# Two-layer block with scan mixer, ternary and low-rank gated feed-forward

A Trainium2 kernel in raw Bass, and a series of changes to it. Each change is traced through the code, then its result is given.

The kernel carries 1024 tokens of width 512 through two layers, in two blocks of four 128-token tiles, with the running sum in the SBUF tensor `X`. One list, `order`, names every step, and each compute engine's program walks that list, emits its share of each step and hands over through semaphores. Weights arrive by DMA, many through the five-slot `stage`, and those that need precision are split into fp16 high and low parts, which `three_passes` multiplies for `U1`, `V1`, `U2`, `w` and `V2`; several SBUF regions hold one group of tensors early and another late through `overlay`. `place_psum` gives most products a PSUM bank and a turn: `full` counts finished products per bank, and `wait_bank` holds TensorE until the bank's previous tenant has been released. At the end the vector engine adds each tile's last product into `X` and counts `out_ready`, and the sync and scalar engines store the tiles.

## The inputs

The reference program's inputs, by name, type and shape:

~~~text
L0_attn_x: float32 [4, 256, 512]
L0_attn_Win: float32 [64, 512]
L0_attn_bin: float32 [64]
L0_attn_ln1_w: float32 [4, 64]
L0_attn_ln1_b: float32 [4, 64]
L0_attn_phz_re: float32 [4, 64]
L0_attn_phz_im: float32 [4, 64]
L0_attn_lc_re: float32 [4, 64]
L0_attn_lc_im: float32 [4, 64]
L0_attn_sc_lin: float32 [4, 64]
L0_attn_ln2_w: float32 [4, 64]
L0_attn_ln2_b: float32 [4, 64]
L0_attn_W1: float32 [4, 256, 64]
L0_attn_b1: float32 [4, 256]
L0_attn_W2: float32 [4, 64, 256]
L0_attn_b2: float32 [4, 64]
L0_attn_lnl_w: float32 [64]
L0_attn_lnl_b: float32 [64]
L0_attn_Wout: float32 [512, 64]
L0_attn_bout: float32 [512]
L0_ffn_gate_t: int32 [1792, 512]
L0_ffn_up_t: int32 [1792, 512]
L0_ffn_down_t: int32 [512, 1792]
L0_ffn_gate_s: float32 [1792]
L0_ffn_up_s: float32 [1792]
L0_ffn_down_s: float32 [512]
L1_attn_mask: int32 [512, 512]
L1_attn_weight: float32 [512, 512]
L1_attn_bias: float32 [512]
L1_ffn_U1: float32 [512, 128]
L1_ffn_V1: float32 [128, 2752]
L1_ffn_U2: float32 [1376, 128]
L1_ffn_V2: float32 [128, 512]
L1_ffn_b1: float32 [2752]
L1_ffn_b2: float32 [512]
~~~

## The kernel

This version passes the check below. Parts that the changes do not touch are left out, as marked.

~~~python
from contextlib import ExitStack
import concourse.bass as bass
from concourse import mybir
F32 = mybir.dt.float32
F16 = mybir.dt.float16
BF16 = mybir.dt.bfloat16
I32 = mybir.dt.int32
ALU = mybir.AluOpType
ACT = mybir.ActivationFunctionType
AX = mybir.AxisListType
P = 128
NTOK, D = 1024, 512
NBLK = 2
BT = NTOK // NBLK
TPB = BT // P
KT = D // P
SEQ = 256
SPB = BT // SEQ
DEPTH, DIM, DFF = 4, 64, 256
FH = DFF // P
FF = 1792
FT = FF // P
INTER, RANK = 1376, 128
IT = -(-INTER // P)
MB = 32
QUAD = 32
ROWPARTS = 3
HSCALE = DIM
EPS = 1e-5
FIRST_LOADS = 4
NSTAGE = 5
UNITS = 3
FIRST = 2
RING = 6
DPIECES = 4
EARLY = (("ident", P), ("sign", 1), ("gate_s", FT), ("up_s", FT), ("re", DEPTH), ("im", DEPTH),
# ... lines 37 to 39 left out
LATE = (("win", KT * DIM), ("w2", DEPTH * FH * DIM), ("twocentre", DIM), ("blockones", P))
def columns(parts):
    at, n = {}, 0
    for name, width in parts:
        at[name] = n
        n += width
    return at, n
EARLY_AT, N_EARLY = columns(EARLY)
LATE_AT, N_LATE = columns(LATE)
def chunks_of(total):
    return [(c, min(c + D, total)) for c in range(0, total, D)]
V1_CHUNKS = chunks_of(2 * INTER)
U2_CHUNKS = chunks_of(IT * RANK)
def dense_order():
    dense = []
    for b in range(NBLK):
        for f in range(FT):
            dense += [("gate", b, f), ("up", b, f)]
        for t in range(TPB):
            dense += [("down", b, t, q) for q in range(DPIECES)]
    dense.insert(U1_AT, ("u1", 0))
    dense += [("hidden", 0, i) for i in range(IT)]
    dense += [("attn", 0, 0), ("hidden_end", 0), ("attn", 0, 1), ("zcopy", 0), ("attn", 0, 2),
              ("out", 0, 0), ("out", 0, 1), ("attn", 0, 3), ("u1", 1), ("out", 0, 2), ("out", 0, 3)]
    hidden = [("hidden", 1, i) for i in range(IT)]
    dense += hidden[:2] + [("attn", 1, 0)] + hidden[2:]
    dense += [("attn", 1, 1), ("hidden_end", 1), ("attn", 1, 2), ("zcopy", 1), ("attn", 1, 3)]
    dense += [("out", 1, t) for t in range(TPB)]
    return dense
def chain(b):
    jobs = [[("win", b), ("ln", b)], [("scale", b)]]
    for l in range(DEPTH):
        jobs += [[("t1", b, l)], [("scan", b, l)], [("zhigh", b, l)], [("zlow", b, l)], [("z", b, l), ("ln", b)],
                 [("scale", b)], [("t3", b, l)], [("low", b, l)], [("w1", b, l)], [("wlow", b, l)],
                 [("w2", b, l), ("ln", b)], [("scale", b)]]
    return jobs + [[("tf", b)], [("low", b, DEPTH)], [("wo", b, 0), ("wo", b, 1)], [("wo", b, 2), ("wo", b, 3)]]
def norm_big(layer, b):
    return ([[("stats", layer, b, t)] for t in range(TPB)] + [[("root", layer, b, 0, TPB)]]
            + [[("norm", layer, b, t)] for t in range(TPB)])
def build_order():
    dense = dense_order()
    after = [[] for _ in dense]
    def place(slots, jobs):
        assert len(slots) == len(jobs)
        for at, job in zip(slots, jobs):
            after[int(at)].append((at, job))
# ... lines 86 to 116 left out
PROLOGUE = (("xt", 0), ("load", 1), ("seed", 0), ("stats", 0), ("root", 0), ("load", 0), ("stats", 1), ("stats", 2),
# ... lines 118 to 122 left out
ACT_NORMS = (3,)
FIRST_DVE = TPB - len(ACT_NORMS)
WORK = {"gate": 4096, "up": 4096, "first": 2048, "down": 1792, "xt": 1024, "yt": 1024, "t1": 1024, "t3": 1024,
        "tf": 1024, "win": 4400, "z": 800, "w1": 2048, "w2": 2600, "wo": 1024, "u1": 6144, "hidden": 4608,
        "hidden_end": 4608, "attn": 6144, "out": 1536}
DRAIN = 2800
EARLY_GROWTHS = 4
WARM = 15
ROOTN = 16
GROWTHS = SEQ.bit_length() - 1
LAG = 3
CODE_LOADS = (("gate", 2, 6), ("up", 2, 6), ("gate", 6, 14), ("up", 6, 14), ("down", 0, 7), ("down", 7, 14))
U1_AT = 85
LOAD_AT = (0, 0, 0, 5.9)
GROW_AT = (0, 0, 0, 1.5, 1.5, 1.5)
LN_AT = (1.9, 2.8, 3.3, 4.2, 6.4, 10.4, 10.8, 12.3, 13)
TABLE_AT = (7.6, 14.9, 24.8, 52.7)
XT_AT = (12.1, 12.4, 13.8, 14.7)
PREP_AT = (0.2, 0.6, 0.8, 0.8)
W1_AT = (15.2, 28.4)
W2_AT = (16.3,)
WOUT_AT = (23.9,)
XBIAS_AT = (18, 43.6)
MASK_AT = (40.7, 45.2, 58, 60.7, 76.7)
# ... lines 147 to 149 left out
CHAIN_AT = ((4.4, 7.4, 9.2, 9.2, 11.1, 11.7, 12.8, 13.6, 15.9, 16.2, 17.4, 18.8, 20, 22.4, 24.9, 24.9, 24.9, 27.2, 29.5, 31.5, 33, 34.5, 35.3, 35.5, 37.2, 40, 41.4, 42.6, 42.9, 42.9, 44.7, 45.9, 47, 47, 49.5, 49.8, 52.1, 53.1, 55.3, 55.3, 57.2, 57.4, 58.8, 60.2, 61.2, 61.2, 64.7, 65.1, 68.3, 68.3, 72.2, 73.7, 74.8, 74.8), (16.3, 18.4, 19.7, 20.6, 20.8, 21.2, 24.8, 26.5, 29.2, 29.3, 31.6, 32.7, 33.4, 34.7, 35.3, 37, 37.5, 38.4, 40, 40.8, 42.8, 42.8, 44.1, 44.1, 46, 48.8, 49.2, 49.7, 50.2, 50.4, 52.1, 53.4, 55.5, 55.7, 58.6, 58.6, 60.4, 62.8, 63, 64.5, 65.6, 65.6, 68.4, 70.6, 72.9, 73.8, 76.6, 76.8, 78, 79.6, 81, 81.6, 84.7, 84.7))
WMASK_AT = (73.4, 87.3, 87.3, 87.9)
W_AT = (83.9, 91.8, 92.2, 94.3)
LN1_AT = ((75.1, 77.7, 77.7, 78.2, 78.7, 80.8, 81.6, 81.6, 81.6, 82.6, 82.6, 82.8, 82.8), (86.7, 95.6, 96.7, 100.9, 101, 101.9, 101.9, 101.9, 103.2, 103.3, 104.8, 104.8, 105.1))
YBIAS_AT = ((102, 108.4, 108.8, 108.8), (111.6, 118.7, 120.2, 123.2))
V2_AT = (96.7,)
def place_psum(order):
# ... lines 157 to 160 left out
    def free_at(key):
        kind, b, *rest = (*key, 0)[:4] if len(key) > 1 else (*key, 0)
        last = {"t1": ("zlow", b, *rest[:1]), "t3": ("low", b, *rest[:1]), "tf": ("low", b, DEPTH),
                "w1": ("wlow", b, *rest[:1]), "attn": ("out", b, *rest[:1]),
                "down": ("down", b, *rest[:1], DPIECES - 1), "hgate": ("hidden", b, *rest[:1]), "xt": ("xl", b, *rest[:1]),
                "hup": ("hidden", b, *rest[:1])}.get(kind, key)
        return begins.get(last, 0) + WORK.get(last[0], 0) + DRAIN
    where, turns, free = {}, [0] * (RING + 2), [0] * RING
    def take(key, bank=None):
        if bank is None:
            bank = min(range(RING), key=lambda i: (free[i], i))
            free[bank] = free_at(key)
        turns[bank] += 1
        where[key] = (bank, turns[bank])
# ... lines 175 to 178 left out
    for step in order:
        kind = step[0]
        if kind in ("gate", "up") and step[1] == 0 and step[2] < FIRST:
            continue
        if kind == "xt" and step[1] == 0 and step[2] >= 2:
            take(step, RING + step[2] - 2)
        elif kind in ("xt", "yt", "t1", "t3", "tf", "wo", "maskones", "gate", "up", "u1"):
            take(step)
        elif kind == "down":
            if step[3] == 0:
                take(("down", *step[1:3]))
        elif kind == "w1":
            for half in range(FH):
                take((*step, half))
        elif kind == "hidden":
            take(("hgate", *step[1:]))
            take(("hup", *step[1:]))
        elif kind == "attn":
            take(step, RING + 1 if step[2] == 0 else None)
        elif kind == "hidden_end":
            take(("zsum", step[1]), RING)
    return where
def two_layers(nc: bass.Bass, x, gate, up, down, mask, weight, v1, u2, u1, v2, params, params2, wide64,
               rows, rows64, out):
    order = build_order()
    psum_at = place_psum(order)
    casts = [s[1:] for s in order if s[0] == "cast"]
    ternary = {e: [c for c in casts if c[0] in ("gate", "up") and e == "act"]
               for e in ("act", "dve")}
    general = [c for c in casts if c[0] in ("U1", "V1", "U2", "w", "V2")]
    small = [c for c in casts if c[0] in ("W1", "Wout")]
    source = {"gate": gate, "up": up, "down": down, "mask": mask, "w": weight}
    with ExitStack() as ctx:
        def sb(name, shape, dt=F32, at=ctx):
            return at.enter_context(nc.sbuf_tensor(name, shape, dt))
        def sem(name):
            return ctx.enter_context(nc.semaphore(name))
        def overlay(first, second):
            size = lambda group: sum(w * (2 if dt == F16 else 4) for _, w, dt in group)
            small, large = sorted((first, second), key=size)
            with ExitStack() as s:
                tiles = {n: s.enter_context(nc.sbuf_tensor(n, [P, w], dt)) for n, w, dt in small}
            tiles |= {n: ctx.enter_context(nc.sbuf_tensor(n, [P, w], dt)) for n, w, dt in large}
            return tiles
        X = sb("X", [P, NTOK // P, D])
        XN = sb("XN", [P, TPB, D])
        stage = sb("stage", [P, NSTAGE, D], I32)
        early, late = sb("early", [P, N_EARLY]), sb("late", [P, N_LATE])
        W1h, W1l = sb("W1h", [P, DEPTH * DFF], F16), sb("W1l", [P, DEPTH * DFF], F16)
        Wouth, Woutl = sb("Wouth", [P, D], F16), sb("Woutl", [P, D], F16)
        ones = sb("ones", [P, P], BF16)
        bc = sb("bc", [P, 2, D])
        rowp = sb("rowp", [P, DEPTH + 1, DIM], BF16)
        centre16 = sb("centre16", [P, DIM], F16)
        r0 = overlay([("xh0", KT * BT, F16), ("xl0", KT * BT, F16), ("winp", 2 * KT * DIM, F16),
                      ("w2p", 2 * DEPTH * FH * DIM, F16)],
                     [("yh0", KT * BT, F16), ("yl0", KT * BT, F16)])
        r5 = overlay([("xh1", KT * BT, F16), ("xl1", KT * BT, F16)], [("U2h", IT * RANK, F16)])
        r6 = overlay([(f"xs{b}", BT, F16) for b in range(NBLK)], [("ph", BT, F16)])
        xs = [r6[f"xs{b}"][:] for b in range(NBLK)]
        r1 = overlay([("gatew", FT * D, F16), ("upw", FT * D, F16)],
                     [("V1h", FT * D, F16), ("V1l", FT * D, F16)])
        r2 = overlay([("hidh", FT * BT, F16), ("hidl", FT * BT, F16)],
                     [("yh1", KT * BT, F16), ("yl1", KT * BT, F16),
                      ("acth", UNITS * BT, F16), ("actl", UNITS * BT, F16)])
        r3 = overlay([("downw", FT * D, F16)],
                     [("V2h", D, F16), ("V2l", D, F16), ("zh", BT, F16), ("zl", BT, F16),
                      ("bias", 2 * D, F32)])
        U2l = sb("U2l", [P, IT * RANK], F16)
        mini = []
        for b in range(NBLK):
            mini += [(f"lno{b}", TPB * P, F32), (f"sh{b}", BT, F16), (f"sl{b}", BT, F16),
                     (f"yffh{b}", FH * BT, F16), (f"yffl{b}", FH * BT, F16)]
        r4 = overlay(mini + [("rot", DEPTH * SEQ, F32), ("rot_t", 2 * SEQ, F32),
                             ("fine", DEPTH * 2 * (ROOTN + 1), F32), ("coarse", DEPTH * 2 * (ROOTN + 1), F32),
                             ("turned", 2 * DEPTH * ROOTN, F32), ("prod", DEPTH * 2 * ROOTN, F32)],
                     [("Wh", KT * D, F16), ("Wl", KT * D, F16)])
        U1h, U1l = sb("U1h", [P, KT * RANK], F16), sb("U1l", [P, KT * RANK], F16)
        silu = sb("silu", [P, UNITS, BT])
        hid = sb("hid", [P, UNITS, BT])
# ... lines 259 to 298 left out
        def col(name, i=0, n=1):
            tile, at = (early, EARLY_AT[name]) if name in EARLY_AT else (late, LATE_AT[name])
            return tile[:, at + i:at + i + n]
# ... lines 302 to 304 left out
        DOWN_S, BOUT = range(2)
        bias = tile(r3, "bias", 2)
        banks = [ctx.enter_context(nc.psum_tensor(f"bank{i}", [P, D], F32)) for i in range(RING + 2)]
# ... lines 308 to 334 left out
        eps_ready = sem("eps_ready")
        size_ready, rad_ready = sem("size_ready"), sem("rad_ready")
        tables_ready, table_ready = sem("tables_ready"), sem("table_ready")
        centre_ready = sem("centre_ready")
        scan_done = [sem(f"scan_done{b}") for b in range(NBLK)]
        scan_hi = [sem(f"scan_hi{b}") for b in range(NBLK)]
        ff_exact = [sem(f"ff_exact{b}") for b in range(NBLK)]
        p_hi, p_lo, z_hi, z_lo = sem("p_hi"), sem("p_lo"), sem("z_hi"), sem("z_lo")
        out_ready, out_done, last_done, x0_in = sem("out_ready"), sem("out_done"), sem("last_done"), sem("x0_in")
        down_read = sem("down_read")
        wo_added = [sem(f"wo_added{b}") for b in range(NBLK)]
        act_used = sem("act_used")
        low_ready = [sem(f"low_ready{b}") for b in range(NBLK)]
        first_act, offset_ready = sem("first_act"), sem("offset_ready")
        xn_act, nmr_ready, neg_ready = sem("xn_act"), sem("nmr_ready"), sem("neg_ready")
        row_ready, ones_ready = sem("row_ready"), sem("ones_ready")
        win_parted, w2_parted = sem("win_parted"), sem("w2_parted")
        sq_ready = [sem(f"sq_ready{b}") for b in range(NBLK)]
        var_ready = [sem(f"var_ready{i}") for i in range(NBLK + 1)]
        root_ready = [sem(f"root_ready{i}") for i in range(NBLK + 1)]
        def wait_full(eng, key):
            bank, turn = psum_at[key]
            eng.wait_ge(full[bank], turn)
        def released(key):
            kind, b, *rest = key if len(key) > 1 else (*key, 0)
            at = b * TPB + (rest[0] if rest else 0) + 1
            return {
                "xt": lambda: (xt_lo, at),
                "yt": lambda: (yt_lo, at),
                "t1": lambda: (z_ready[b], rest[0] + 1),
                "t3": lambda: (low_ready[b], rest[0] + 1),
                "tf": lambda: (low_ready[b], DEPTH + 1),
                "w1": lambda: (ff_ready[b], FH * rest[0] + rest[1] + 1),
                "wo": lambda: (wo_added[b], rest[0] + 1),
                "gate": lambda: (silu_ready, unit(b, rest[0]) + 1),
                "up": lambda: (hid_ready, unit(b, rest[0]) + 1),
                "down": lambda: (down_read, at),
                "maskones": lambda: (mask_on, 1),
                "u1": lambda: (p_lo, b + 1),
                "hgate": lambda: (silu_ready, unit1(b, rest[0]) + 1),
                "hup": lambda: (hid_ready, unit1(b, rest[0]) + 1),
                "zsum": lambda: (z_lo, b + 1),
                "attn": lambda: (out_ready, at),
            }[kind]()
        tenant = {v: k for k, v in psum_at.items()}
        def wait_bank(pe, key):
            bank, turn = psum_at[key]
            if turn > 1:
                pe.wait_ge(*released(tenant[bank, turn - 1]))
        def bank_of(key):
            return banks[psum_at[key][0]]
        def full_of(key):
            return full[psum_at[key][0]]
        def landed(eng, cast):
            n = casts.index(cast)
            eng.wait_ge(stage_in[n % NSTAGE], 16 * (n // NSTAGE + 1))
        def wait_codes(eng, *cast):
            for by in codes_ready:
                if cast in ternary[by]:
                    eng.wait_ge(codes_ready[by], ternary[by].index(cast) + 1)
            for i, (kind, first, end) in enumerate(CODE_LOADS):
                if kind == cast[0] and first <= cast[1] < end:
                    eng.wait_ge(codes_in[i], 16)
        def slot(cast):
            return casts.index(cast) % NSTAGE
        def chunk_range(kind, i):
            c0, c1 = {"V1": V1_CHUNKS, "U2": U2_CHUNKS}[kind][i] if kind in ("V1", "U2") else \
                (i * D, (i + 1) * D)
            return c0, c1
        def unit(b, f):
            return b * FT + f
        def unit1(b, i):
            return NBLK * FT + b * IT + i
        rows_of = lambda i: min(P, INTER - i * P)
        ln_count = 2 * DEPTH + 1
        def outer(eng, l, part, work):
            n = [P, ROOTN, ROOTN]
            dst = rot[:, l, :].rearrange("p (a c) -> p a c", a=ROOTN)
            tmp_ = rot_t[:, work, :].rearrange("p (a c) -> p a c", a=ROOTN)
            if part == 2:
                return eng.tensor_tensor(dst, dst, tmp_, ALU.add)
            return eng.tensor_tensor(tmp_ if part else dst, turned[:, part, l, :].unsqueeze(2).to_broadcast(n),
                                     fine[:, l, 0:ROOTN, part].unsqueeze(1).to_broadcast(n), ALU.mult)
        block = ctx.enter_context(nc.Block())
        @block.sync
        def _(sp):
            def load(n):
                kind, i = casts[n]
                if n >= NSTAGE:
                    before = casts[n - NSTAGE]
                    if before[0] in codes:
                        wait_codes(sp, *before)
                    elif before in general:
                        sp.wait_ge(part_lo, general.index(before) + 1)
                    elif before in small:
                        sp.wait_ge(small_lo, small.index(before) + 1)
                    else:
                        sp.wait_ge(masked, before[1] + 1)
                if kind in ("V1", "U2", "W1", "Wout"):
                    c0, c1 = chunk_range(kind, i)
                    at = DEPTH * DFF if kind == "Wout" else 0
                    src = {"V1": v1, "U2": u2}.get(kind, wide64)[:, at + c0:at + c1]
                elif kind in ("U1", "V2"):
                    src, c0, c1 = (u1 if kind == "U1" else v2), 0, D
                else:
                    src, c0, c1 = source[kind][i], 0, D
                dst = stage[:, n % NSTAGE, 0:c1 - c0]
                if kind not in ("gate", "up", "down", "mask"):
                    dst = dst.bitcast(F32)
                sp.dma_start(dst, src).then_inc(stage_in[n % NSTAGE], 16)
            sp.dma_start(X[:, 0, 0:D // 2], x[0][:, 0:D // 2]).then_inc(x_in[0], 16)
            for t in range(1, TPB):
                sp.dma_start(X[:, t, :], x[t]).then_inc(x_in[t], 16)
            for n in range(FIRST_LOADS):
                load(n)
            sp.dma_start(tmp[:, 0:(DEPTH + 1) * DIM], rows64[0].partition_broadcast(P)).then_inc(row64_in, 16)
            sp.dma_start(late[:], params2).then_inc(late_in, 16)
            for t in range(TPB, 2 * TPB):
                sp.dma_start(X[:, t, :], x[t]).then_inc(x_in[t], 16)
            sp.wait_ge(codes_in[0], 16)
            for n in range(FIRST_LOADS, NSTAGE):
                load(n)
            sp.dma_start(bc[:], rows[0:2].partition_broadcast(P)).then_inc(bc_in, 16)
            for n in range(NSTAGE, len(casts)):
                load(n)
            wait_full(sp, ("down", 1, TPB - 1))
            sp.dma_start(bias, rows[2:4].partition_broadcast(P)).then_inc(bias_in, 16)
            for t in range(NTOK // P):
                sp.wait_ge(out_ready, t + 1)
                c = slice(0, D // 2) if t == NTOK // P - 1 else slice(0, D)
                sp.dma_start(out[t][:, c], X[:, t, c]).then_inc(out_done, 16)
            sp.wait_ge(out_done, 16 * (NTOK // P))
            sp.wait_ge(last_done, 16)
        @block.tensor
        def _(pe):
            def transpose_tile(key, ready, count):
                wait_bank(pe, key)
                pe.wait_ge(ready, count)
                for k in range(KT):
                    mm = pe.transpose(bank_of(key)[:, k * P:(k + 1) * P],
                                      XN[:, key[2], k * P:(k + 1) * P], ident)
                mm.then_inc(full_of(key), 1)
            def three_passes(dst, lhs, rhs, first, last):
                pe.matmul(dst, lhs[0], rhs[0], start=first, stop=False)
                pe.matmul(dst, lhs[0], rhs[1], start=False, stop=False)
                return pe.matmul(dst, lhs[1], rhs[0], start=False, stop=last)
            def low_rank_down(b, i):
                n = unit1(b, i)
                pe.wait_ge(hid_lo, n + 1)
                if i == 0:
                    if b == 0:
                        pe.wait_ge(part_lo, general.index(("U2", 0)) + 1)
                        pe.wait_ge(ln_ready[0], ln_count)
                    else:
                        pe.wait_ge(z_lo, 1)
                if b == 0 and i * RANK // D > 0:
                    pe.wait_ge(part_lo, general.index(("U2", i * RANK // D)) + 1)
                K, c = rows_of(i), slice(i * RANK, (i + 1) * RANK)
                mm = three_passes(banks[RING][:], [w[0:K, c] for w in split["U2"]],
                                  [a[0:K, n % UNITS, :] for a in (acth, actl)], i == 0, i == IT - 1)
                return mm.then_inc(full[RING] if i == IT - 1 else act_used, 1)
            def add_row(b, i, first):
                n = ROWPARTS * QUAD
                pe.matmul(hrow[b], ones[0:n, :], rowp[0:n, i:i + 1, :].to_broadcast([n, TPB, DIM]),
                          start=first, stop=False, skip_group_check=True)
            def gate_up(key, c, f):
                kind, b = key[0:2]
                for k in range(KT):
                    w = codes[kind][:, f, k * P:(k + 1) * P]
                    pe.matmul(bank_of(key)[:, c], w, xh[b][:, k, c], start=(k == 0), stop=False)
                    mm = pe.matmul(bank_of(key)[:, c], w, xl[b][:, k, c], start=False, stop=(k == KT - 1))
                return mm
            def constants():
                pe.matmul(banks[0][:], ones[:], ones[:, 0:1].to_broadcast([P, D]), start=True, stop=True)
# ... lines 509 to 512 left out
            for step in order:
# ... lines 514 to 540 left out
                elif kind in ("t1", "t3", "tf"):
# ... lines 542 to 546 left out
                    for t in range(TPB):
                        mm = pe.transpose(bank_of(step)[0:n, t * P:(t + 1) * P], lno[b][:, t, 0:n], ident)
                    mm.then_inc(full_of(step), 1)
                elif kind == "z":
                    _, b, l = step
# ... lines 552 to 558 left out
                elif kind == "w1":
# ... lines 560 to 562 left out
                    for half in range(FH):
# ... lines 564 to 567 left out
                        pe.matmul(bank_of(key)[:], W1l[:, c], xs[b], start=False,
                                  stop=True).then_inc(full_of(key), 1)
                elif kind == "w2":
                    _, b, l = step
# ... lines 572 to 581 left out
                elif kind == "wo":
# ... lines 583 to 588 left out
                    pe.matmul(bank_of(step)[:], xs[b][:, c], Woutl[:], start=False,
                              stop=True).then_inc(full_of(step), 1)
                elif kind == "first":
                    _, t, f = step
                    pe.wait_ge(xt_lo, t + 1)
                    for kind in ("gate", "up"):
                        wait_codes(pe, kind, f)
                        mm = gate_up((kind, 0, f), slice(t * P, (t + 1) * P), f)
                        if t == TPB - 1:
                            mm.then_inc(full_of((kind, 0, f)), 1)
                elif kind in ("gate", "up") and (step[1] > 0 or step[2] >= FIRST):
                    _, b, f = step
                    wait_bank(pe, step)
                    wait_codes(pe, kind, f)
                    pe.wait_ge(xt_lo, TPB * (b + 1))
                    gate_up(step, slice(0, BT), f).then_inc(full_of(step), 1)
                elif kind == "down":
                    _, b, t, q = step
# ... lines 607 to 618 left out
                    if q == DPIECES - 1:
                        mm.then_inc(full_of(key), 1)
                elif kind == "maskones":
                    wait_bank(pe, step)
                    pe.wait_ge(masked, KT)
                    pe.matmul(bank_of(step)[:, 0:KT * D // MB], col("blockones", 0, P), msum[:],
                              start=True, stop=True).then_inc(full_of(step), 1)
                elif kind == "u1":
                    b = step[1]
# ... lines 628 to 630 left out
                    for k in range(KT):
                        c = slice(k * RANK, (k + 1) * RANK)
                        mm = three_passes(bank_of(step)[:], [w[:, c] for w in split["U1"]],
                                          [yh[b][:, k, :], yl[b][:, k, :]], k == 0, k == KT - 1)
                    mm.then_inc(full_of(step), 1)
                elif kind == "hidden":
                    _, b, i = step
# ... lines 638 to 641 left out
                    for key, off in ((("hgate", b, i), 0), (("hup", b, i), INTER)):
                        wait_bank(pe, key)
                        c = slice(off + i * P, off + i * P + rows_of(i))
                        three_passes(bank_of(key)[0:rows_of(i), :], [w[:, c] for w in split["V1"]],
                                     [ph, pl], True, True).then_inc(full_of(key), 1)
                    if i >= LAG:
                        low_rank_down(b, i - LAG)
                elif kind == "hidden_end":
                    b = step[1]
                    for i in range(IT - LAG, IT):
                        low_rank_down(b, i)
                elif kind == "attn":
                    _, b, t = step
                    wait_bank(pe, step)
                    if b == 0:
                        pe.wait_ge(part_lo, general.index(("w", KT - 1)) + 1)
                    if (b, t) == (0, 0):
                        pe.wait_ge(ln_ready[1], ln_count)
                    c = slice(t * P, (t + 1) * P)
                    for k in range(KT):
                        three_passes(bank_of(step)[:], [yh[b][:, k, c], yl[b][:, k, c]],
                                     [Wh[:, k, :], Wl[:, k, :]], k == 0, False)
                elif kind == "out":
                    _, b, t = step
                    pe.wait_ge(z_lo, b + 1)
                    pe.wait_ge(part_lo, general.index(("V2", 0)) + 1)
                    c = slice(t * P, (t + 1) * P)
                    key = ("attn", b, t)
                    three_passes(bank_of(key)[:], [zh[:, c], zl[:, c]], split["V2"],
                                 False, True).then_inc(full_of(key), 1)
        @block.scalar
        def _(act):
            def hidden_hi(n):
                act.wait_ge(hid_ready, n + 1)
                if n < NBLK * FT:
                    if n == FT:
                        wait_full(act, ("down", 0, TPB - 1))
                    act.activation(hidh[:, n % FT, :], hid[:, n % UNITS, :], ACT.Copy).then_inc(hid_hi, 1)
                else:
                    b, i = divmod(n - NBLK * FT, IT)
                    K = rows_of(i)
                    if i >= UNITS:
                        act.wait_ge(act_used, b * (IT - 1) + i - UNITS + 1)
                    act.activation(acth[0:K, n % UNITS, :], hid[0:K, n % UNITS, :],
                                   ACT.Copy).then_inc(hid_hi, 1)
# ... lines 687 to 692 left out
            for step in order:
# ... lines 694 to 727 left out
                elif kind == "yt":
                    _, b, t = step
                    wait_full(act, step)
                    src = bank_of(step)[:].rearrange("p (k n) -> p k n", k=KT)
                    act.activation(yh[b][:, :, t * P:(t + 1) * P], src, ACT.Copy).then_inc(yt_hi, 1)
                elif kind == "ln":
                    b = step[1]
# ... lines 735 to 780 left out
                elif kind == "hidden":
                    _, b, i = step
                    n = unit1(b, i)
                    K = rows_of(i)
# ... lines 785 to 787 left out
                                   bias=col("fb_gate", i)[0:K, :]).then_inc(silu_ready, 1)
                    if i >= 1:
                        hidden_hi(n - 1)
                elif kind == "hidden_end":
                    hidden_hi(unit1(step[1], IT - 1))
                elif kind == "zcopy":
                    wait_full(act, ("zsum", step[1]))
                    act.activation(zh, banks[RING][:], ACT.Copy).then_inc(z_hi, 1)
            last = NTOK // P - 1
            act.wait_ge(out_ready, last + 1)
            act.dma_start(out[last][:, D // 2:D], X[:, last, D // 2:D]).then_inc(last_done, 16)
        @block.vector
        def _(dve):
            counts = {}
            def emit(ins, signal=dve_chain, hold=True):
                counts[id(signal)] = counts.get(id(signal), 0) + 1
                ins.then_inc(signal, 1)
                if hold:
                    dve.wait_ge(signal, counts[id(signal)])
            def less_mean(rows, total, signal=dve_chain):
                emit(dve.tensor_reduce(total, rows, AX.X, ALU.add))
                emit(dve.scalar_tensor_tensor(out=rows, in0=rows, scalar=float(HSCALE),
                                              in1=total.unsqueeze(2).to_broadcast(list(rows.shape)),
                                              op0=ALU.mult, op1=ALU.subtract), signal)
            emit(dve.memset(ones[:], 1.0 / QUAD), ones_ready)
            mini_norms = [0] * NBLK
            for step in order:
# ... lines 815 to 833 left out
                elif kind == "norm":
                    _, layer, b, t = step
                    n = b * TPB + t
                    if (layer, b) == (0, 1) or ((layer, b) == (0, 0) and t in ACT_NORMS):
                        continue
                    dve.wait_ge(root_ready[NBLK], t + 1 if (layer, b) == (0, 0) else
                                TPB + layer * NBLK + b)
                    before = layer * NBLK + b - 1
                    if before >= 0:
                        wait_full(dve, ("yt" if before >= NBLK else "xt", before % NBLK, t))
                    emit(dve.tensor_scalar(XN[:, t, :], X[:, n, :], mv[:, t, 0:1], root[NBLK][:, t:t + 1],
                                           ALU.subtract, ALU.mult), xn_ready)
# ... lines 846 to 915 left out
                elif kind == "low":
                    b = step[1]
                    dve.wait_ge(y_ready[b], 2 * step[2] + 2 if step[2] < DEPTH else 2 * DEPTH + 1)
                    exact = bank_of(("t3", b, step[2]) if step[2] < DEPTH else ("tf", b))[0:DIM, :]
                    emit(dve.tensor_tensor(xs[b][DIM:P, :], exact, xs[b][0:DIM, :], ALU.subtract), low_ready[b])
# ... lines 921 to 924 left out
                elif kind == "wlow":
                    _, b, l = step
                    for half in range(FH):
                        dve.wait_ge(ff_exact[b], FH * l + half + 1)
                        emit(dve.tensor_tensor(yffl[b][:, half, :], bank_of(("w1", b, l, half))[:],
                                               yffh[b][:, half, :], ALU.subtract), ff_ready[b])
# ... lines 931 to 954 left out
                elif kind == "cast" and step[1:] not in ternary["act"]:
# ... lines 956 to 960 left out
                        emit(dve.tensor_copy(codes[what][:, i, :], src), codes_ready["dve"])
                    elif what == "mask":
                        nb = D // MB
                        emit(dve.tensor_reduce(msum[:, i * nb:(i + 1) * nb],
                                               src.rearrange("p (a n) -> p a n", n=MB), AX.X, ALU.add),
                             masked)
                    else:
                        src = src.bitcast(F32)
                        if what == "V1":
                            wait_full(dve, ("up", 1, i))
                        if what == "U2":
                            wait_full(dve, ("up", 1, FT - 1))
                        if what == "V2":
                            wait_full(dve, ("down", 1, TPB - 1))
                        if what == "w":
                            dve.wait_ge(w_masked, i + 1)
                        hi = split[what][0]
                        emit(dve.tensor_copy(hi[:, c0:c1], src), part_hi)
                elif kind == "maskones":
                    wait_full(dve, step)
                    emit(dve.tensor_scalar(m01[:], bank_of(step)[:, 0:KT * D // MB], 0.0, None,
                                           ALU.is_gt), mask_on)
                elif kind == "up":
                    _, b, f = step
                    n = unit(b, f)
# ... lines 986 to 1013 left out
                elif kind == "hidden":
                    _, b, i = step
                    n = unit1(b, i)
                    K = rows_of(i)
# ... lines 1018 to 1021 left out
                    emit(dve.scalar_tensor_tensor(out=hid[0:K, n % UNITS, :], in0=bank_of(key)[0:K, :],
                                                  scalar=col("fb_up", i)[0:K, :],
                                                  in1=silu[0:K, n % UNITS, :],
                                                  op0=ALU.add, op1=ALU.mult), hid_ready)
                elif kind == "zcopy":
                    dve.wait_ge(z_hi, step[1] + 1)
                    emit(dve.tensor_tensor(zl, banks[RING][:], zh, ALU.subtract), z_lo)
                elif kind == "out":
                    _, b, t = step
                    n = b * TPB + t
                    dve.wait_ge(y_biased, n + 1)
                    wait_full(dve, ("attn", b, t))
                    emit(dve.tensor_tensor(X[:, n, :], X[:, n, :], bank_of(("attn", b, t))[:],
                                           ALU.add), out_ready)
        @block.gpsimd
        def _(pool):
            done = [0]
            def link(ins):
                done[0] += 1
                ins.then_inc(pool_chain, 1)
                pool.wait_ge(pool_chain, done[0])
            link(pool.memset(powers[:, 0, :], -0.5))
            link(pool.memset(powers[:, 1, :], 0.5))
# ... lines 1045 to 1050 left out
            def inverse_root(i, t=0, n=TPB):
                rooted[i] += 1
                pool.wait_ge(var_ready[i], rooted[i])
                pool.tensor_tensor(root[i][:, t:t + n], var[i][:, t:t + n], powers[:, 0, t:t + n],
                                   ALU.pow).then_inc(root_ready[i], 1)
            for step in order:
# ... lines 1057 to 1104 left out
                elif kind == "load":
                    what, first, end = CODE_LOADS[step[1]]
                    pool.dma_start(codes[what][:, first:end, :],
                                   source[what][first:end].rearrange("f p d -> p f d")).then_inc(
                                       codes_in[step[1]], 16)
                elif kind == "root":
# ... lines 1111 to 1121 left out
                elif kind == "xbias":
# ... lines 1123 to 1128 left out
                    for t in range(TPB):
# ... lines 1130 to 1132 left out
                        pool.tensor_tensor(X[:, n, :], X[:, n, :], bc[:, BOUT, :],
                                           ALU.add).then_inc(x_biased, 1)
                elif kind == "ybias":
                    n = step[1] * TPB + step[2]
# ... lines 1137 to 1139 left out
                    pool.wait_ge(xn_ready, FIRST_DVE + n + 1)
                    pool.tensor_tensor(X[:, n, :], X[:, n, :], bias[:, 0, :], ALU.add).then_inc(y_biased, 1)
                elif kind == "up":
                    n = unit(step[1], step[2])
# ... lines 1144 to 1146 left out
                elif kind == "hidden":
                    n = unit1(step[1], step[2])
                    K = rows_of(step[2])
# ... lines 1150 to 1166 left out
def kernel(**inputs):
# ... lines 1168 to 1171 left out
    A = {k[8:]: v for k, v in a.items() if k.startswith("L0_attn_")}
    tern = {k[7:]: v for k, v in a.items() if k.startswith("L0_ffn_")}
    low = {k[7:]: v for k, v in a.items() if k.startswith("L1_ffn_")}
    def tiles(m, n):
        return np.ascontiguousarray(m.reshape(n, P).T)
    def both(m):
        return np.concatenate([m.T, m.T])
    def inter(m):
        padded = np.zeros(IT * P, m.dtype)
        padded[:INTER] = m
        return tiles(padded, IT)
# ... lines 1183 to 1202 left out
    def codes_in(m):
        return m.reshape(FT, P, KT, P).transpose(0, 3, 2, 1).reshape(FT, P, D)
    arrays = {
# ... lines 1206 to 1216 left out
        "wide64": np.tile(np.concatenate([A["W1"].transpose(2, 0, 1).reshape(DIM, DEPTH * DFF),
# ... lines 1218 to 1223 left out
    for name, value in arrays.items():
        value = np.ascontiguousarray(value)
        feeds[f"in_{name}"] = value
        args.append(nc.dram_tensor(f"in_{name}", value.shape, mybir.dt.from_np(value.dtype),
                                   kind="ExternalInput").ap())
    out = nc.dram_tensor("out_x", (NTOK // P, P, D), F32, kind="ExternalOutput").ap()
# ... lines 1230 to 1233 left out
~~~

## The check

Each version is built for the chip and then run in the instruction-level simulator with its race detector on. The run must end, and the outputs must be finite and agree with the reference within bounds. A version can fail by a data race (a PSUM bank conflict among them), a semaphore race, a deadlock, NaN or inf, wrong values, a read of memory that it has not written, or a refusal by the build. The simulator fills memory that was never written with NaN and refuses most reads of bytes that still belong to an earlier tile.

## Change 1, to the kernel above

~~~diff
--- before.py
+++ after.py
@@ -341,6 +341,7 @@
         ff_exact = [sem(f"ff_exact{b}") for b in range(NBLK)]
         p_hi, p_lo, z_hi, z_lo = sem("p_hi"), sem("p_lo"), sem("z_hi"), sem("z_lo")
         out_ready, out_done, last_done, x0_in = sem("out_ready"), sem("out_done"), sem("last_done"), sem("x0_in")
+        last_full, last_ready = sem("last_full"), sem("last_ready")
         down_read = sem("down_read")
         wo_added = [sem(f"wo_added{b}") for b in range(NBLK)]
         act_used = sem("act_used")
@@ -459,10 +460,11 @@
                 load(n)
             wait_full(sp, ("down", 1, TPB - 1))
             sp.dma_start(bias, rows[2:4].partition_broadcast(P)).then_inc(bias_in, 16)
-            for t in range(NTOK // P):
+            for t in range(NTOK // P - 1):
                 sp.wait_ge(out_ready, t + 1)
-                c = slice(0, D // 2) if t == NTOK // P - 1 else slice(0, D)
-                sp.dma_start(out[t][:, c], X[:, t, c]).then_inc(out_done, 16)
+                sp.dma_start(out[t], X[:, t, :]).then_inc(out_done, 16)
+            sp.wait_ge(last_ready, 1)
+            sp.dma_start(out[NTOK // P - 1][:, 0:D // 2], X[:, NTOK // P - 1, 0:D // 2]).then_inc(out_done, 16)
             sp.wait_ge(out_done, 16 * (NTOK // P))
             sp.wait_ge(last_done, 16)
         @block.tensor
@@ -474,10 +476,10 @@
                     mm = pe.transpose(bank_of(key)[:, k * P:(k + 1) * P],
                                       XN[:, key[2], k * P:(k + 1) * P], ident)
                 mm.then_inc(full_of(key), 1)
-            def three_passes(dst, lhs, rhs, first, last):
-                pe.matmul(dst, lhs[0], rhs[0], start=first, stop=False)
-                pe.matmul(dst, lhs[0], rhs[1], start=False, stop=False)
-                return pe.matmul(dst, lhs[1], rhs[0], start=False, stop=last)
+            def three_passes(dst, lhs, rhs, first, last, parts=False):
+                pe.matmul(dst, lhs[0], rhs[0], start=first, stop=False, skip_group_check=parts)
+                pe.matmul(dst, lhs[0], rhs[1], start=False, stop=False, skip_group_check=parts)
+                return pe.matmul(dst, lhs[1], rhs[0], start=False, stop=last, skip_group_check=parts)
             def low_rank_down(b, i):
                 n = unit1(b, i)
                 pe.wait_ge(hid_lo, n + 1)
@@ -660,15 +662,20 @@
                     c = slice(t * P, (t + 1) * P)
                     for k in range(KT):
                         three_passes(bank_of(step)[:], [yh[b][:, k, c], yl[b][:, k, c]],
-                                     [Wh[:, k, :], Wl[:, k, :]], k == 0, False)
+                                     [Wh[:, k, :], Wl[:, k, :]], k == 0, False, b * TPB + t == NTOK // P - 1)
                 elif kind == "out":
                     _, b, t = step
                     pe.wait_ge(z_lo, b + 1)
                     pe.wait_ge(part_lo, general.index(("V2", 0)) + 1)
                     c = slice(t * P, (t + 1) * P)
                     key = ("attn", b, t)
-                    three_passes(bank_of(key)[:], [zh[:, c], zl[:, c]], split["V2"],
-                                 False, True).then_inc(full_of(key), 1)
+                    if b * TPB + t < NTOK // P - 1:
+                        three_passes(bank_of(key)[:], [zh[:, c], zl[:, c]], split["V2"],
+                                     False, True).then_inc(full_of(key), 1)
+                        continue
+                    for half in (slice(0, D // 2), slice(D // 2, D)):
+                        three_passes(bank_of(key)[:, half], [zh[:, c], zl[:, c]], [w[:, half] for w in split["V2"]],
+                                     False, False, True).then_inc(last_full, 1)
         @block.scalar
         def _(act):
             def hidden_hi(n):
@@ -794,7 +801,7 @@
                     wait_full(act, ("zsum", step[1]))
                     act.activation(zh, banks[RING][:], ACT.Copy).then_inc(z_hi, 1)
             last = NTOK // P - 1
-            act.wait_ge(out_ready, last + 1)
+            act.wait_ge(last_ready, 2)
             act.dma_start(out[last][:, D // 2:D], X[:, last, D // 2:D]).then_inc(last_done, 16)
         @block.vector
         def _(dve):
@@ -1030,6 +1037,12 @@
                     _, b, t = step
                     n = b * TPB + t
                     dve.wait_ge(y_biased, n + 1)
+                    if n == NTOK // P - 1:
+                        for i, half in enumerate((slice(0, D // 2), slice(D // 2, D))):
+                            dve.wait_ge(last_full, i + 1)
+                            emit(dve.tensor_tensor(X[:, n, half], X[:, n, half], bank_of(("attn", b, t))[:, half],
+                                                   ALU.add), last_ready)
+                        continue
                     wait_full(dve, ("attn", b, t))
                     emit(dve.tensor_tensor(X[:, n, :], X[:, n, :], bank_of(("attn", b, t))[:],
                                            ALU.add), out_ready)
~~~

The change computes the last output tile's final product in two column halves of one PSUM bank, counted by `last_full`, and adds and stores each half separately under `last_ready`. Two things are to be checked: whether the vector engine's read of the first half never coincides with TensorE's writes to the same bank, and whether each half's accumulation is complete when `last_full` announces it.

For the last tile the `out` step issues six matmuls into `bank_of(key)`: three over columns 0 to 255, then three over columns 256 to 511. The third and the sixth each add 1 to `last_full`, and the loop over `half` has no wait between them. The vector engine's first add follows `dve.wait_ge(last_full, 1)` and reads columns 0 to 255 of the same bank. That count places it after the third matmul only; the fourth, fifth and sixth may write while it reads, on the same 128 partitions. The Trainium skill's page "PSUM — Partial Sum Buffer" states that two engines on one bank and quadrant collide even at disjoint columns. The first place does not hold.

The sums themselves are complete. The `attn` step has put twelve matmuls into all 512 columns beforehand, matmuls finish in program order, and each increment sits on a half's third pass. The second add, behind a count of 2, follows all six. The first add and the second half's writes remain an unordered pair on one bank.

Verdict: it fails with a data race.

Result: the version failed with a data race.

~~~text
PsumBankConflict: PSUM bank conflict (core 0): DVE READ(bank3) and the earlier PE WRITE(bank3) both use PSUM bank 3, partitions 0-31, and nothing orders them: the earlier instruction is PE instruction #1680 and engine DVE is only synchronized with PE instructions through #1677. Two engines may not access one 2048-byte PSUM bank within the same 32-partition quadrant at the same time, reads included and whether or not their bytes overlap (here partitions 0-127 on PE and 0-127 on DVE): the bank is one single-ported RAM per partition and the hardware does not arbitrate. On trn2 the NEFF runs to completion and NRT reports TRAINIUM_NC_ERROR_TYPE_PSUM_COLLISION (NRT_EXEC_COMPLETED_WITH_ERR, code 1004), a colliding read can return corrupted data and a colliding Activation or DVE write is mostly dropped; measured for every pairing of a PE write, an Activation read or write and a DVE read or write in one block, clean across quadrants and across banks. Order the two with a semaphore wait, or put them on different banks. (neuron-cc's scheduler fences such pairs, in a pass concourse does not run; Tile serializes the accesses to each PSUM bank.)
[cut]
~~~

## Change 2, to the kernel above

~~~diff
--- before.py
+++ after.py
@@ -195,6 +195,8 @@
             take(("hup", *step[1:]))
         elif kind == "attn":
             take(step, RING + 1 if step[2] == 0 else None)
+            if step == ("attn", NBLK - 1, TPB - 1):
+                take(("tail",))
         elif kind == "hidden_end":
             take(("zsum", step[1]), RING)
     return where
@@ -341,6 +343,7 @@
         ff_exact = [sem(f"ff_exact{b}") for b in range(NBLK)]
         p_hi, p_lo, z_hi, z_lo = sem("p_hi"), sem("p_lo"), sem("z_hi"), sem("z_lo")
         out_ready, out_done, last_done, x0_in = sem("out_ready"), sem("out_done"), sem("last_done"), sem("x0_in")
+        last_full, last_ready = sem("last_full"), sem("last_ready")
         down_read = sem("down_read")
         wo_added = [sem(f"wo_added{b}") for b in range(NBLK)]
         act_used = sem("act_used")
@@ -383,6 +386,10 @@
                 pe.wait_ge(*released(tenant[bank, turn - 1]))
         def bank_of(key):
             return banks[psum_at[key][0]]
+        def halves(key):
+            if key == ("attn", NBLK - 1, TPB - 1):
+                return [(key, slice(0, D // 2)), (("tail",), slice(D // 2, D))]
+            return [(key, slice(0, D))]
         def full_of(key):
             return full[psum_at[key][0]]
         def landed(eng, cast):
@@ -459,10 +466,11 @@
                 load(n)
             wait_full(sp, ("down", 1, TPB - 1))
             sp.dma_start(bias, rows[2:4].partition_broadcast(P)).then_inc(bias_in, 16)
-            for t in range(NTOK // P):
+            for t in range(NTOK // P - 1):
                 sp.wait_ge(out_ready, t + 1)
-                c = slice(0, D // 2) if t == NTOK // P - 1 else slice(0, D)
-                sp.dma_start(out[t][:, c], X[:, t, c]).then_inc(out_done, 16)
+                sp.dma_start(out[t], X[:, t, :]).then_inc(out_done, 16)
+            sp.wait_ge(last_ready, 1)
+            sp.dma_start(out[NTOK // P - 1][:, 0:D // 2], X[:, NTOK // P - 1, 0:D // 2]).then_inc(out_done, 16)
             sp.wait_ge(out_done, 16 * (NTOK // P))
             sp.wait_ge(last_done, 16)
         @block.tensor
@@ -658,17 +666,20 @@
                     if (b, t) == (0, 0):
                         pe.wait_ge(ln_ready[1], ln_count)
                     c = slice(t * P, (t + 1) * P)
-                    for k in range(KT):
-                        three_passes(bank_of(step)[:], [yh[b][:, k, c], yl[b][:, k, c]],
-                                     [Wh[:, k, :], Wl[:, k, :]], k == 0, False)
+                    if b * TPB + t == NTOK // P - 1:
+                        wait_bank(pe, ("tail",))
+                    for key, n in halves(step):
+                        for k in range(KT):
+                            three_passes(bank_of(key)[:, n], [yh[b][:, k, c], yl[b][:, k, c]],
+                                         [Wh[:, k, n], Wl[:, k, n]], k == 0, False)
                 elif kind == "out":
                     _, b, t = step
                     pe.wait_ge(z_lo, b + 1)
                     pe.wait_ge(part_lo, general.index(("V2", 0)) + 1)
                     c = slice(t * P, (t + 1) * P)
-                    key = ("attn", b, t)
-                    three_passes(bank_of(key)[:], [zh[:, c], zl[:, c]], split["V2"],
-                                 False, True).then_inc(full_of(key), 1)
+                    for key, n in halves(("attn", b, t)):
+                        three_passes(bank_of(key)[:, n], [zh[:, c], zl[:, c]], [w[:, n] for w in split["V2"]],
+                                     False, True).then_inc(full_of(key), 1)
         @block.scalar
         def _(act):
             def hidden_hi(n):
@@ -794,7 +805,7 @@
                     wait_full(act, ("zsum", step[1]))
                     act.activation(zh, banks[RING][:], ACT.Copy).then_inc(z_hi, 1)
             last = NTOK // P - 1
-            act.wait_ge(out_ready, last + 1)
+            act.wait_ge(last_ready, 2)
             act.dma_start(out[last][:, D // 2:D], X[:, last, D // 2:D]).then_inc(last_done, 16)
         @block.vector
         def _(dve):
@@ -1030,9 +1041,10 @@
                     _, b, t = step
                     n = b * TPB + t
                     dve.wait_ge(y_biased, n + 1)
-                    wait_full(dve, ("attn", b, t))
-                    emit(dve.tensor_tensor(X[:, n, :], X[:, n, :], bank_of(("attn", b, t))[:],
-                                           ALU.add), out_ready)
+                    for key, c in halves(("attn", b, t)):
+                        wait_full(dve, key)
+                        emit(dve.tensor_tensor(X[:, n, c], X[:, n, c], bank_of(key)[:, c], ALU.add),
+                             last_ready if n == NTOK // P - 1 else out_ready)
         @block.gpsimd
         def _(pool):
             done = [0]
~~~

The change gives the second column half of the last output tile its own PSUM bank, keyed `("tail",)`, and adds and stores the two halves separately under `last_ready`. Two things are to be checked: whether the previous tenant of the `("tail",)` bank is released without TensorE work that follows `wait_bank(pe, ("tail",))`, and whether every wait on `out_ready` and `last_ready` asks for a count that is reached.

`take(("tail",))` picks the ring bank with the smallest `free`. `free_at` counts a hidden product's bank from its `hidden` step plus 4608 and 2800, and an `attn` bank from its later `out` step. Before `("attn", 1, 1)` the six ring banks belong to the gate and up products of hidden units 8, 9 and 10. `("attn", 1, 1)` and `("attn", 1, 2)` take unit 8's pair; `("attn", 1, 3)` and `("tail",)` take unit 9's. `released` then names `silu_ready` or `hid_ready` at 28 + 11 + 9 + 1 = 49, raised in the `hidden` step from products issued before this wait. No `out` matmul is needed.

For tiles 0 to 6 `halves` has one entry, so `out_ready` reaches 7; tile 7 has two, so `last_ready` reaches 2. Sync awaits `out_ready` at 1 to 7 and `last_ready` at 1, scalar awaits `last_ready` at 2, and `released` asks at most 4 for the first block's `attn` banks. Eight sync stores give `out_done` 128, and the scalar store gives `last_done` 16. Each add follows `full` of its own bank.

Verdict: it passes the check.

Result: the version passed the check.

## Change 3, on top of change 2

~~~diff
--- before.py
+++ after.py
@@ -343,7 +343,7 @@
         ff_exact = [sem(f"ff_exact{b}") for b in range(NBLK)]
         p_hi, p_lo, z_hi, z_lo = sem("p_hi"), sem("p_lo"), sem("z_hi"), sem("z_lo")
         out_ready, out_done, last_done, x0_in = sem("out_ready"), sem("out_done"), sem("last_done"), sem("x0_in")
-        last_full, last_ready = sem("last_full"), sem("last_ready")
+        last_ready = sem("last_ready")
         down_read = sem("down_read")
         wo_added = [sem(f"wo_added{b}") for b in range(NBLK)]
         act_used = sem("act_used")
@@ -805,7 +805,7 @@
                     wait_full(act, ("zsum", step[1]))
                     act.activation(zh, banks[RING][:], ACT.Copy).then_inc(z_hi, 1)
             last = NTOK // P - 1
-            act.wait_ge(last_ready, 2)
+            act.wait_ge(out_ready, last + 1)
             act.dma_start(out[last][:, D // 2:D], X[:, last, D // 2:D]).then_inc(last_done, 16)
         @block.vector
         def _(dve):
~~~

The change removes the semaphore `last_full` and makes the scalar engine's store of the last tile's second half wait for `out_ready` at `last + 1` instead of `last_ready` at 2. Two things are to be checked: whether the vector engine's increments bring `out_ready` to `last + 1`, and whether that wait orders the store after the add into `X[:, last, D // 2:D]`.

`NTOK // P` is 8, so `last` is 7 and the scalar engine now waits for `out_ready` at 8. In the vector engine's `out` step each entry of `halves` emits one increment, to `last_ready if n == NTOK // P - 1 else out_ready`. Tiles 0 to 6 have one entry each, which brings `out_ready` to 7. Tile 7 has two entries, and both go to `last_ready`. With tile 7 the `out` steps are over, and `out_ready` stays one short.

The add into `X[:, last, D // 2:D]` raises `last_ready` from 1 to 2, a count the scalar engine no longer looks at. A wait on `out_ready` says nothing about that add, and here it never passes.

The scalar engine therefore never issues `act.dma_start(out[last][:, D // 2:D], ...)`, and `last_done` stays at 0. The sync engine stores seven whole tiles and, after `last_ready` 1, the first half of tile 7. `out_done` reaches 8 * 16 = 128, and the engine then stands at `sp.wait_ge(last_done, 16)`. Neither engine can move again.

Verdict: it deadlocks.

Result: the version deadlocked.

~~~text
DeadlockException: Deadlock detected!
simulate(): machine quiescent with 5 timeline(s) still parked — deadlock:
  Core 0: ACT is stuck at I-2846 (DMACopy, kernel.py:809): out_ready (Sem180) is 7 and must be >= 8. Everything found on this core that adds to it has run; DVE I-3794 (TensorTensor, kernel.py:1046) is the last in program order.
  Core 0: PL is stuck at I-4176 (EventSemaphore, just after kernel.py:1153): barrier_Pool_Activation_PE_DVE_SP_gather (Sem96) is 2 and must be >= 4. ACT I-4167 (Drain, just after kernel.py:809) would add 1, but comes 2 instructions after I-2846, where ACT is stuck; 1 more instruction would add to it.
[cut]
~~~

## Change 4, on top of change 2

~~~diff
--- before.py
+++ after.py
@@ -343,7 +343,7 @@
         ff_exact = [sem(f"ff_exact{b}") for b in range(NBLK)]
         p_hi, p_lo, z_hi, z_lo = sem("p_hi"), sem("p_lo"), sem("z_hi"), sem("z_lo")
         out_ready, out_done, last_done, x0_in = sem("out_ready"), sem("out_done"), sem("last_done"), sem("x0_in")
-        last_full, last_ready = sem("last_full"), sem("last_ready")
+        last_ready = sem("last_ready")
         down_read = sem("down_read")
         wo_added = [sem(f"wo_added{b}") for b in range(NBLK)]
         act_used = sem("act_used")
@@ -466,11 +466,10 @@
                 load(n)
             wait_full(sp, ("down", 1, TPB - 1))
             sp.dma_start(bias, rows[2:4].partition_broadcast(P)).then_inc(bias_in, 16)
-            for t in range(NTOK // P - 1):
+            for t in range(NTOK // P):
                 sp.wait_ge(out_ready, t + 1)
-                sp.dma_start(out[t], X[:, t, :]).then_inc(out_done, 16)
-            sp.wait_ge(last_ready, 1)
-            sp.dma_start(out[NTOK // P - 1][:, 0:D // 2], X[:, NTOK // P - 1, 0:D // 2]).then_inc(out_done, 16)
+                c = slice(0, D // 2) if t == NTOK // P - 1 else slice(0, D)
+                sp.dma_start(out[t][:, c], X[:, t, c]).then_inc(out_done, 16)
             sp.wait_ge(out_done, 16 * (NTOK // P))
             sp.wait_ge(last_done, 16)
         @block.tensor
~~~

The change removes the semaphore `last_full` and returns the sync engine's store of the last tile's first half to the loop, where it waits on `out_ready` instead of `last_ready`. Two things are to be checked: whether `out_ready` is incremented `NTOK // P` times, and whether the stores issued bring `out_done` to `16 * (NTOK // P)`.

The sync loop now runs `t` from 0 to 7 and waits for `out_ready` at `t + 1`, so its last wait asks for 8. The vector engine's `out` step still walks `halves` and signals `last_ready if n == NTOK // P - 1 else out_ready`. Tiles 0 to 6 give one increment each, 7 in all. Tile 7's two adds both go to `last_ready`, which reaches 2. `out_ready` is incremented seven times, not eight.

Each store adds 16 to `out_done`, and `16 * (NTOK // P)` is 128, which takes eight stores. The loop issues those for tiles 0 to 6, worth 112. The eighth, of `X[:, 7, 0:256]`, sits behind the wait for 8 and is never issued, so the line `sp.wait_ge(out_done, 16 * (NTOK // P))` is not even reached.

The scalar engine's store is unaffected: `last_ready` at 2 lets its store go and `last_done` gets its 16. By then the vector engine has emitted its last `out` add, so what the sync engine waits for has no source left. The sync program stops for good inside its loop.

Verdict: it deadlocks.

Result: the version deadlocked.

~~~text
DeadlockException: Deadlock detected!
simulate(): machine quiescent with 5 timeline(s) still parked — deadlock:
  Core 0: SP is stuck at I-128 (DMACopy, kernel.py:472): out_ready (Sem180) is 7 and must be >= 8. Everything found on this core that adds to it has run; DVE I-3794 (TensorTensor, kernel.py:1045) is the last in program order.
  Core 0: PL is stuck at I-4176 (EventSemaphore, just after kernel.py:1152): barrier_Pool_Activation_PE_DVE_SP_gather (Sem96) is 3 and must be >= 4. SP I-4173 (Drain, just after kernel.py:472) would add 1, but comes 3 instructions after I-128, where SP is stuck.
  Core 0: DVE is stuck at I-4172 (EventSemaphore, just after kernel.py:1045): barrier_Pool_Activation_PE_DVE_SP_release (Sem97) is 0 and must be >= 1. PL I-4177 (EventSemaphore) would add 4, but comes 1 instruction after I-4176, where PL is stuck.
[cut]
~~~
